# A change to a kernel

A Trainium2 kernel in raw Bass. Each change is traced through the code before it is run; then its result is given, and at the end why.

## The inputs

From the reference program:

~~~python
kernel_name = 'mk_adaln_ffn_d1_seqx_r8_79b45e'
~~~

The reference program's inputs, by name, type and shape:

~~~text
x: float32 [128, 32, 512]
itok_B_2_6: int32 [128]
L0_cond_W_gate: float32 [1376, 512]
L0_cond_W_up: float32 [1376, 512]
L0_cond_W_down: float32 [512, 1376]
L0_cond_A_gate: float32 [1, 16, 16, 512]
L0_cond_B_gate: float32 [1, 16, 1376, 16]
L0_cond_A_up: float32 [1, 16, 16, 512]
L0_cond_B_up: float32 [1, 16, 1376, 16]
L0_cond_A_down: float32 [1, 16, 16, 1376]
L0_cond_B_down: float32 [1, 16, 512, 16]
L0_ffn_weight_2bit: int32 [512, 512]
L0_ffn_weight_scale: float32 [1]
L0_ffn_bias: float32 [512]
~~~

## The kernel

This version passes the check below. Parts that the changes do not touch are left out, as marked.

~~~python
from contextlib import ExitStack
import numpy as np
import concourse.bass as bass
from concourse import mybir
F32 = mybir.dt.float32
F32R = mybir.dt.float32r
I32 = mybir.dt.int32
ALU = mybir.AluOpType
ACT = mybir.ActivationFunctionType
AX_X = mybir.AxisListType.X
P = 128
TOKENS = 4096
SEQ = 32
TILE = 256
TILES = TOKENS // TILE
BATCH = TOKENS // SEQ
ENTRIES = TILE // SEQ
SUBS = TILE // P
H = 512
KC = H // P
FF = 1376
FC = -(-FF // P)
FIRST_WIDTH = FF - (FC - 1) * P
WIDTHS = [FIRST_WIDTH] + (FC - 1) * [P]
STARTS = [sum(WIDTHS[:f]) for f in range(FC + 1)]
RANK = 16
LORAS = 16
SCALE = 0.5
PAIR = 2 * RANK
STACK = 3 * PAIR
WIDE = 2 * TILE
WIDE_TILES = TOKENS // WIDE
WIDE_ENTRIES = WIDE // SEQ
WIDE_SUBS = WIDE // P
EPS = 1e-5
AGU = 2 * KC * RANK
FIRST = 6
ROW = 2 * FF + H
PIECES = [(0, FIRST), (FIRST, FC)]
def piece_columns(piece):
# ... lines 41 to 46 stand in the diff
def wd_turn(f):
    return f + max(0, f - WQ_FROM)
def wq_turn(k):
    return WQ_FROM + 2 * k + 1
def build(nc, x_tok, x_feat, lora_index, places, pair_masks, w_gu, w_down, w_2bit, a_gu, a_down, b_rows,
          scale_col, bias_rows,
          block_mask_in, identity_in, out):
    with ExitStack() as ctx:
        def sb(name, shape, dt=F32):
            return ctx.enter_context(nc.sbuf_tensor(name, shape, dt))
        def ps(name, shape):
            return ctx.enter_context(nc.psum_tensor(name, shape, F32))
        def sem(name):
            return ctx.enter_context(nc.semaphore(name))
        wgu = sb("wgu", [P, 2, 2 * (FF - FIRST_WIDTH) * KC], F32R)
        wgu_first = sb("wgu_first", [P, 2, KC, 2, P], F32R)
        wd = sb("wd", [P, 2, FC, H], F32R)
        wq = sb("wq", [P, KC, H], F32R)
        x_raw = sb("x_raw", [P, WIDE_ENTRIES, KC * SEQ])
        a_raw = sb("a_raw", [P, ENTRIES, AGU])
        b_raw = sb("b_raw", [P, 2 * FF])
        rows = sb("rows", [P, 3 * SUBS, H])
        bias = sb("bias", [P, H])
        wscale = sb("wscale", [P, 1])
        amax = sb("amax", [P, WIDE_SUBS])
# ... lines 72 to 78 stand in the diff
        stage_d = rows[:, 4:6, :]
        ps_misc = ps("ps_misc", [P, 512])
        ps_td = ps("ps_td", [P, 512])
        with ExitStack() as general_only:
# ... lines 83 to 87 left out
            a_split = gsb("a_split", [P, 2, KC, 2 * ENTRIES * RANK])
# ... lines 89 to 102 left out
        norm = rows[:, 0:SUBS, :]
        x_res = rows[:, SUBS:2 * SUBS, :]
        out_rows = rows[:, 2 * SUBS:3 * SUBS, :]
        xw = sb("xw", [P, 2, KC, WIDE], F32R)
        bp_split = sb("bp_split", [P, 2, 2, P], F32R)
        adp_split = sb("adp_split", [P, 2, 2 * PAIR], F32R)
        first_split = sb("first_split", [P, 2, WIDE], F32R)
        actp_split = sb("actp_split", [P, 2, 2, WIDE], F32R)
        actp_full = sb("actp_full", [P, WIDE])
# ... lines 112 to 131 stand in the diff
        identity_columns = wgu_first[:, 1, 0:2, :, FIRST_WIDTH:P].rearrange("p k g c -> p (k g) c")
        block_mask = mask_columns.bitcast(F32)
        general_identity = identity_columns.bitcast(F32)
        dt_last = [dt_split, t_split[:, :, :, :].rearrange("p a g t -> p a (g t)")
                   .rearrange("p a (k t) -> p a k t", k=KC)]
        ps_last = [ps_misc[:, :], ps_gate[:, 0, :]]
        t_psum = ps_misc[:, :].rearrange("p (g t) -> p g t", g=2)
# ... lines 139 to 151 left out
        const_in = sem("const_in")
# ... lines 153 to 163 left out
        res_in = [sem(f"res{s}_in") for s in range(WIDE_SUBS)]
        stored_rows = [sem(f"stored{s}") for s in range(WIDE_SUBS)]
        x_used = sem("x_used")
# ... lines 167 to 172 stand in the diff
        wd_lo = sem("wd_lo")
        wq_ready = sem("wq_ready")
        x_hi = sem("x_hi")
# ... lines 176 to 194 left out
        amax_steps = sem("amax_steps")
        drained = sem("drained")
        rinv_ready = sem("rinv_ready")
        norm_ready = sem("norm_ready")
        dt_hi = sem("dt_hi")
        dt_lo = sem("dt_lo")
        ffn_biased = sem("ffn_biased")
        ffn_scaled = sem("ffn_scaled")
# ... lines 203 to 208 left out
        blocks_done = sem("blocks_done")
        transposed = sem("transposed")
        ffn_done = sem("ffn_done")
# ... lines 212 to 242 left out
        def plan_at(first_row, tile, e):
            half, at = divmod(e, ENTRIES // 2)
# ... lines 245 to 250 left out
        def wide_entry_at(eng, tile, e):
            return entry_at(eng, 2 * tile + e // ENTRIES, e % ENTRIES)
# ... lines 253 to 255 left out
        def load_wide_x_entry(eng, tile, e, done=x_in):
            eng.dma_start(x_raw[:, e, :], x_feat[bass.ds(wide_entry_at(eng, tile, e), 1), :, :]
                          .rearrange("a p n -> (a p) n")).then_inc(done, 16)
        def load_a(eng, idx, e, done):
            eng.dma_start(a_raw[:, e, :], a_gu[bass.ds(idx, 1), :, :].rearrange("a p n -> (a p) n")).then_inc(done, 16)
        def load_wgu(eng, f):
            at, n = chunk_gu(f)
            if f >= 2:
                eng.wait_ge(wgu_lo, f - 1)
            eng.dma_start(stage_gu[:, f % 2, 0:n], w_gu[:, at:at + n]).then_inc(wgu_in[f % 2], 16)
        def load_wd(eng, f):
            n = wd_turn(f)
            if f >= 2:
                eng.wait_ge(wd_lo, f - 1 if f <= WQ_FROM else f)
            eng.dma_start(stage_d[0:WIDTHS[f], n % 2, :], w_down[STARTS[f]:STARTS[f + 1], :]
                          ).then_inc(wd_in[n % 2], 16)
        def store(eng, tile, rows_from=(0, SEQ, 2 * SEQ, 3 * SEQ)):
            for s in range(SUBS):
                eng.wait_ge(out_ready, SUBS * tile + s + 1)
                for at in rows_from:
                    entry = entry_at(eng, tile, (s * P + at) // SEQ)
# ... lines 277 to 285 stand in the diff
            eng.wait_ge(plan_ready, 1)
            return eng.value_load(plan_flag, min_val=0, max_val=1)
        def wgu_chunk(part, f):
            if f == 0:
                return wgu_first[:, part, :, :, 0:FIRST_WIDTH]
            at, n = chunk_gu(f)
            at -= chunk_gu(1)[0]
            return wgu[:, part, at:at + n].rearrange("p (k g w) -> p k g w", k=KC, g=2)
# ... lines 294 to 297 left out
        def last_bank(s):
            return (ps_misc, pp_gate, pp_up, ps_td)[s][:, :]
        def last_dt(s):
            if s == 1:
                return tp_split[:, :, :].rearrange("p a (k t) -> p a k t", k=KC)
            if s >= 2:
                return actp_split[:, :, 3 - s, :].rearrange("p a (k t) -> p a k t", k=KC)
            return dtp_split
        block = ctx.enter_context(nc.Block())
        @block.sync
        def _(sp):
# ... lines 309 to 317 left out
            def gather_rows(dst, idx, a, b, done, first_row=0, copies=1):
                for copy in range(copies):
                    for e in range(len(idx)):
                        at = first_row + copy * PAIR + e * RANK
                        sp.dma_start(dst[at:at + RANK, :], b_rows[bass.ds(idx[e], 1), :, a:b]
                                     .rearrange("a r n -> (a r) n")).then_inc(done, 16)
# ... lines 324 to 337 left out
            def load_residual(tile):
                for e in range(ENTRIES):
                    s, at = e * SEQ // P, e * SEQ % P
                    sp.dma_start(x_res[at:at + SEQ, s, :], x_tok[bass.ds(entry_at(sp, tile, e), 1), :, :]
                                 .rearrange("a t n -> (a t) n")).then_inc(xres_in, 16)
            def load_wq(k):
# ... lines 344 to 348 left out
                sp.dma_start(stage_d[:, n % 2, :].bitcast(I32), w_2bit[:, k, :]).then_inc(wd_in[n % 2], 16)
            def general_program():
# ... lines 351 to 354 left out
                sp.dma_start(bd_raw[:, TILE:TILE + P], identity_in).then_inc(mask_in, 16)
# ... lines 356 to 374 left out
                sp.dma_start(wscale[:, :], scale_col).then_inc(const_in, 16)
                sp.dma_start(bias[:, :], bias_rows).then_inc(const_in, 16)
# ... lines 377 to 427 left out
            def load_mask(tile, mask, done):
                run = sp.value_load(plan_run[:, bass.ds(tile, 1)], min_val=0, max_val=WIDE_ENTRIES)
                sp.dma_start(mask, pair_masks[bass.ds(run, 1), :, :].rearrange("a p n -> (a p) n")
                             ).then_inc(done, 16)
            def gather_pair_bd(idx):
                gather_rows(bdp_raw, idx, 2 * FF, ROW, bd_in)
            def load_wide_residual(tile, s):
                if not (isinstance(tile, int) and tile == 0):
                    sp.wait_ge(stored_rows[s], 16 * 4 * tile)
                for at in range(0, P, SEQ):
# ... lines 438 to 443 stand in the diff
                idx = pair_loras(0)
                load_mask(0, mask_gu, mask_gu_in)
                gather_b(idx, 0, 2)
# ... lines 447 to 451 left out
                load_wd(sp, 3)
                gather_ad(adp_raw, idx, 1)
                gather_pair_bd(idx)
# ... lines 455 to 461 stand in the diff
                load_wd(sp, 5)
                load_wide_x(1, 0, 6)
                load_wgu(sp, 7)
# ... lines 465 to 469 left out
                load_wide_x(1, 12, WIDE_ENTRIES)
# ... lines 471 to 486 left out
                sp.wait_ge(bd_ready, 1)
                gather_pair_bd(idx)
                rows_used(1, 1)
# ... lines 490 to 497 stand in the diff
                    sp.wait_ge(a_ready, tile)
                    gather_a(idx)
                    sp.wait_ge(t_masked, tile)
                    load_mask(tile, mask_gu, mask_gu_in)
                    sp.wait_ge(td_masked, tile - 1)
# ... lines 503 to 521 stand in the diff
                        load_wide_residual(WIDE_TILES - 1, s - 1)
                load_wide_residual(WIDE_TILES - 1, WIDE_SUBS - 1)
                for s in range(WIDE_SUBS):
                    store_wide(sp, WIDE_TILES - 1, s, (0, SEQ))
                for s in range(WIDE_SUBS):
                    sp.wait_ge(stored_rows[s], 16 * 4 * WIDE_TILES)
# ... lines 528 to 539 left out
        def _(pool):
# ... lines 541 to 552 left out
            def split_bd(tile):
                if not (isinstance(tile, int) and tile == 0):
                    pool.wait_ge(blocks_done, SUBS * tile)
# ... lines 556 to 567 left out
            def place_mask_and_identity():
                pool.wait_ge(mask_in, 32)
                for columns, at in ((mask_columns, 0), (identity_columns, TILE)):
                    n = columns.shape[1]
                    pool.tensor_tensor(columns, bd_raw[:, at:at + n * SEQ].rearrange("p (e t) -> p e t", t=SEQ),
                                       ones[:, :, None].to_broadcast([P, n, SEQ]), ALU.mult).then_inc(mask_ready, 1)
# ... lines 574 to 595 left out
            def split_pair_bd(tile):
                if not (isinstance(tile, int) and tile == 0):
                    pool.wait_ge(blocks_done, WIDE_SUBS * tile)
                pool.wait_ge(bd_in, 16 * 2 * (tile + 1))
                pool.tensor_tensor(wd[STACK:P, 0, 0, :], bdp_raw, ones[STACK:P, :].to_broadcast([PAIR, H]), ALU.mult
                                   ).then_inc(bd_hi, 1)
                pool.wait_ge(bd_hi, tile + 1)
                pool.tensor_tensor(wd[STACK:P, 1, 0, :], bdp_raw, wd[STACK:P, 0, 0, :].bitcast(F32), ALU.subtract
                                   ).then_inc(bd_ready, 1)
                pool.wait_ge(bd_ready, tile + 1)
            def add_bias_to_residual(tile):
                for s in range(WIDE_SUBS):
                    pool.wait_ge(res_in[s], 16 * 4 * (tile + 1))
                    pool.tensor_tensor(res_rows(s), res_rows(s), bias[:, :], ALU.add).then_inc(res_biased, 1)
# ... lines 610 to 616 stand in the diff
                    pool.wait_ge(a_ready, tile + 2)
                    split_pair_bd(tile)
                add_bias_to_residual(WIDE_TILES - 2)
                pool.wait_ge(res_biased, WIDE_SUBS * (WIDE_TILES - 1))
                split_pair_bd(WIDE_TILES - 1)
                add_bias_to_residual(WIDE_TILES - 1)
# ... lines 623 to 631 left out
        def _(act):
            def split_hi_wgu(f):
                act.wait_ge(wgu_in[f % 2], 16 * (f // 2 + 1))
                nc.scalar.activation(wgu_chunk(0, f), stage_gu_chunk(f), ACT.Copy).then_inc(wgu_hi, 1)
            def split_hi_wd(f):
                w, n = WIDTHS[f], wd_turn(f)
                act.wait_ge(wd_in[n % 2], 16 * (n // 2 + 1))
                nc.scalar.activation(wd[0:w, 0, f, :], stage_d[0:w, n % 2, :], ACT.Copy).then_inc(wd_hi, 1)
            def split_hi_b(tile, f):
                w = WIDTHS[f]
                at = 2 * STARTS[f]
# ... lines 643 to 650 left out
            def drain_down(tile, s):
                act.wait_ge(blocks_done, SUBS * tile + s + 1)
                nc.scalar.activation(norm[:, s, :], ps_down[:, s, :], ACT.Copy).then_inc(drained, 1)
            def normalise(tile, s, source):
                act.wait_ge(rinv_ready, SUBS * tile + s + 1)
                nc.scalar.activation(norm[:, s, :], source[:, s, :], ACT.Copy, scale=rinv[:, s:s + 1]
                                     ).then_inc(norm_ready, 1)
            def split_hi_transposed(tile, s, ps_block, dt=dt_split):
                act.wait_ge(transposed, SUBS * tile + s + 1)
                if dt is dt_split and (s > 0 or not (isinstance(tile, int) and tile == 0)):
                    act.wait_ge(ffn_done, SUBS * tile + s)
                nc.scalar.activation(dt[:, 0, :, :], ps_block.rearrange("p (k t) -> p k t", k=KC),
                                     ACT.Copy).then_inc(dt_hi, 1)
            def split_hi_t(tile):
                act.wait_ge(t_masked, tile + 1)
                nc.scalar.activation(t_split[:, 0, :, :], t_psum, ACT.Copy).then_inc(t_hi, 1)
# ... lines 667 to 684 left out
            def run_tile(tile, first):
                if first:
                    act.wait_ge(a_in, 16 * ENTRIES)
                    for k in range(KC):
                        nc.scalar.activation(a_split_chunk(0, k), a_raw_chunk(k, ENTRIES), ACT.Copy).then_inc(a_hi, 1)
# ... lines 690 to 692 left out
                nc.scalar.activation(xs_split(0), x_by_chunk, ACT.Copy).then_inc(x_hi, 1)
# ... lines 694 to 738 left out
            def hi_x(tile, k):
                act.wait_ge(x_used, KC * tile - KC + k + 1)
                nc.scalar.activation(xw_split(0)[:, k], xw_by_chunk[:, k], ACT.Copy).then_inc(x_hi, 1)
            def hi_first_x(half):
                e = half * ENTRIES
                act.wait_ge(x_half_in if half else x_in, 16 * ENTRIES)
                for k in (0, 2):
                    nc.scalar.activation(xw_split(0)[:, k:k + 2, e:e + ENTRIES], xw_by_chunk[:, k:k + 2, e:e + ENTRIES],
                                         ACT.Copy).then_inc(x_hi, 1)
            def hi_b(tile, f):
                w = WIDTHS[f]
                at = 2 * STARTS[f]
# ... lines 751 to 758 left out
            def hi_t(tile):
                act.wait_ge(t_masked, tile + 1)
                for first_row, done in ((2 * PAIR, t_hi), (0, t_hi_again)):
                    nc.scalar.activation(tp_split[first_row:first_row + PAIR, :, :], t_full, ACT.Copy
                                         ).then_inc(done, 1)
            def copy_td_part(tile):
                act.wait_ge(td_done, FC * (tile + 1))
                nc.scalar.activation(td_lo_part, ps_td[PAIR:2 * PAIR, :], ACT.Copy).then_inc(td_copied, 1)
            def hi_td(tile):
                act.wait_ge(td_masked, tile + 1)
                nc.scalar.activation(first_split[STACK:P, 0, :], td_full, ACT.Copy).then_inc(td_hi, 1)
            def silu(tile, f):
                w = WIDTHS[f]
                act.wait_ge(gate_done, FC * tile + f + 1)
                if not (isinstance(tile, int) and tile == 0 and f == 0):
                    act.wait_ge(act_lo, FC * tile + f)
                source = ps_misc if f == 1 else pp_gate
                nc.scalar.activation(actp_full[0:w, :], source[0:w, :], ACT.Silu).then_inc(silu_done, 1)
            def hi_act(tile, f):
                w = WIDTHS[f]
                act.wait_ge(act_done, FC * tile + f + 1)
                if f == 0:
                    if not (isinstance(tile, int) and tile == 0):
                        act.wait_ge(blocks_done, WIDE_SUBS * tile)
                    target = first_split[0:w, 0, :]
                else:
                    if f >= 3:
                        act.wait_ge(down_done, (FC - 1) * tile + f - 2)
                    elif not (isinstance(tile, int) and tile == 0):
# ... lines 788 to 800 stand in the diff
                    nc.scalar.activation(a_pair_chunk(0, k), a_raw_chunk(k, 2), ACT.Copy).then_inc(a_hi, 1)
                hi_first_x(0)
                load_wide_x_entry(act, 0, WIDE_ENTRIES - 2, x_half_in)
                load_wide_x_entry(act, 0, WIDE_ENTRIES - 1, x_half_in)
# ... lines 805 to 828 left out
            def next_tile(tile):
                act.wait_ge(x_in, 16 * WIDE_ENTRIES * tile + 16 * ENTRIES)
                for k in range(KC):
                    hi_x(tile, k)
                hi_act(tile - 1, FC - 1)
                hi_b(tile, 0)
                hi_b(tile, 1)
                copy_td_part(tile - 1)
# ... lines 837 to 849 stand in the diff
                    if f < FC - 1:
                        hi_b(tile, f + 1)
# ... lines 852 to 869 stand in the diff
                first_tile()
                with act.Fori(1, WIDE_TILES) as tile:
                    next_tile(tile)
                last_rows()
            act.wait_ge(ones_ready, 1)
            nc.scalar.activation(rinv[:, 0:1], ones[:, :], ACT.Silu)
# ... lines 876 to 889 left out
        def _(dve):
            def split_lo_wgu(f):
                dve.wait_ge(wgu_hi, f + 1)
                nc.vector.tensor_tensor(wgu_chunk(1, f), stage_gu_chunk(f), wgu_chunk(0, f).bitcast(F32),
                                        ALU.subtract).then_inc(wgu_lo, 1)
            def split_lo_wd(f):
                w, n = WIDTHS[f], wd_turn(f)
                dve.wait_ge(wd_hi, f + 1)
                nc.vector.tensor_tensor(wd[0:w, 1, f, :], stage_d[0:w, n % 2, :], wd[0:w, 0, f, :].bitcast(F32),
                                        ALU.subtract).then_inc(wd_lo, 1)
# ... lines 900 to 904 left out
            def split_lo_b(tile, f):
                w = WIDTHS[f]
                at = 2 * STARTS[f]
# ... lines 908 to 912 left out
            def split_ad(tile, f):
# ... lines 914 to 922 left out
                nc.vector.tensor_tensor(lo, raw, hi.bitcast(F32), ALU.subtract).then_inc(ad_ready, 1)
            def block_scales(tile, s, source):
                done = 2 * (SUBS * tile + s)
                if source is ps_down:
                    dve.wait_ge(blocks_done, SUBS * tile + s + 1)
                else:
                    dve.wait_ge(drained, SUBS * tile + s + 1)
                nc.vector.tensor_reduce(amax[:, s:s + 1], source[:, s, :], AX_X, ALU.max,
                                        apply_absolute_value=True).then_inc(amax_steps, 1)
                dve.wait_ge(amax_steps, done + 1)
                nc.vector.tensor_scalar(amax[:, s:s + 1], amax[:, s:s + 1], EPS, None, ALU.max
                                        ).then_inc(amax_steps, 1)
                dve.wait_ge(amax_steps, done + 2)
                nc.vector.reciprocal(rinv[:, s:s + 1], amax[:, s:s + 1]).then_inc(rinv_ready, 1)
                nc.vector.tensor_tensor(ascale[:, s:s + 1], amax[:, s:s + 1], wscale[:, :], ALU.mult
                                        ).then_inc(ffn_scaled, 1)
            def split_lo_transposed(tile, s, ps_block, dt=dt_split):
                dve.wait_ge(dt_hi, SUBS * tile + s + 1)
                nc.vector.tensor_tensor(dt[:, 1, :, :], ps_block.rearrange("p (k t) -> p k t", k=KC),
                                        dt[:, 0, :, :].bitcast(F32), ALU.subtract).then_inc(dt_lo, 1)
# ... lines 943 to 948 left out
            def split_lo_t(tile):
                dve.wait_ge(t_hi, tile + 1)
                nc.vector.tensor_tensor(t_split[:, 1, :, :], t_psum, t_split[:, 0, :, :].bitcast(F32),
                                        ALU.subtract).then_inc(t_lo, 1)
            def mask_down_lora(tile):
                dve.wait_ge(td_done, FC * (tile + 1))
                td_entries = td_psum.rearrange("p (e t) -> p e t", e=ENTRIES)
                nc.vector.tensor_tensor(td_entries, td_entries, block_mask, ALU.mult).then_inc(td_masked, 1)
            def split_lo_down_lora(tile):
# ... lines 958 to 960 left out
                nc.vector.tensor_tensor(td_split[:, 1, :], td_psum, td_split[:, 0, :].bitcast(F32),
                                        ALU.subtract).then_inc(td_ready, 1)
            def scale_and_bias(tile, s, ps_block):
                dve.wait_ge(xres_in, 16 * ENTRIES * (tile + 1))
                dve.wait_ge(ffn_scaled, SUBS * (tile + 1))
                dve.wait_ge(ffn_done, SUBS * tile + s + 1)
                nc.vector.scalar_tensor_tensor(out_rows[:, s, :], ps_block, ascale[:, s:s + 1], bias[:, :],
                                               ALU.mult, ALU.add).then_inc(ffn_biased, 1)
            def gate_times_up(tile, f):
# ... lines 970 to 972 left out
                nc.vector.tensor_tensor(act_full[0:w, f % 2, :], ps_up[0:w, f % 2, 0:TILE],
                                        act_full[0:w, f % 2, :], ALU.mult).then_inc(act_done, 1)
# ... lines 975 to 1085 left out
            def lo_x(tile, k):
                dve.wait_ge(x_hi, KC * tile + k + 1)
                nc.vector.tensor_tensor(xw_split(1)[:, k], xw_by_chunk[:, k], xw_split(0)[:, k].bitcast(F32),
                                        ALU.subtract).then_inc(x_lo, 1)
# ... lines 1090 to 1097 left out
            def lo_b(tile, f):
                w = WIDTHS[f]
                at = 2 * STARTS[f]
# ... lines 1101 to 1105 left out
            def ad(tile, f):
# ... lines 1107 to 1116 left out
                nc.vector.tensor_tensor(lo, raw, hi.bitcast(F32), ALU.subtract).then_inc(ad_ready, 1)
# ... lines 1118 to 1123 left out
            def lo_t(tile):
                dve.wait_ge(t_hi, tile + 1)
                nc.vector.tensor_tensor(tp_split[PAIR:2 * PAIR, :, :], t_full,
                                        tp_split[2 * PAIR:STACK, :, :].bitcast(F32), ALU.subtract).then_inc(t_lo, 1)
            def mask_td(tile):
# ... lines 1129 to 1132 left out
                nc.vector.tensor_tensor(td_full, td_full, mask_d, ALU.mult).then_inc(td_masked, 1)
            def lo_td(tile):
                dve.wait_ge(td_hi, tile + 1)
                nc.vector.tensor_tensor(first_split[STACK:P, 1, :], td_full,
                                        first_split[STACK:P, 0, :].bitcast(F32), ALU.subtract).then_inc(td_ready, 1)
            def multiply(tile, f):
                w = WIDTHS[f]
                dve.wait_ge(silu_done, FC * tile + f + 1)
                dve.wait_ge(up_done, FC * tile + f + 1)
                nc.vector.tensor_tensor(actp_full[0:w, :], up_bank(tile, f)[0:w, :], actp_full[0:w, :], ALU.mult
                                        ).then_inc(act_done, 1)
            def lo_act(tile, f):
                w = WIDTHS[f]
                dve.wait_ge(act_hi, FC * tile + f + 1)
# ... lines 1147 to 1168 stand in the diff
                dve.wait_ge(ffn_done, WIDE_SUBS * tile + s + 1)
                nc.vector.scalar_tensor_tensor(res_rows(s), ps_block, ascale[:, s:s + 1], res_rows(s),
                                               ALU.mult, ALU.add).then_inc(out_ready, 1)
            def first_tile():
                for k in range(KC):
                    dve.wait_ge(a_hi, k + 1)
                    last = nc.vector.tensor_tensor(a_pair_chunk(1, k), a_raw_chunk(k, 2),
                                                   a_pair_chunk(0, k).bitcast(F32), ALU.subtract)
# ... lines 1177 to 1194 left out
                for f in range(2, FC):
                    if f < FC - 2:
                        split_lo_wgu(f + 2)
                    multiply(0, f)
                    if f < FC - 1:
                        lo_b(0, f + 1)
                        lo_act(0, f)
                        ad(0, f)
# ... lines 1203 to 1209 stand in the diff
                lo_x(tile, 2)
                lo_x(tile, 3)
                lo_act(tile - 1, FC - 1)
# ... lines 1213 to 1215 left out
                mask_pair_t(tile)
                mask_td(tile - 1)
                lo_t(tile)
# ... lines 1219 to 1241 stand in the diff
                tile = WIDE_TILES - 1
                lo_act(tile, FC - 1)
# ... lines 1244 to 1254 stand in the diff
                first_tile()
                with dve.Fori(1, WIDE_TILES) as tile:
                    next_tile(tile)
# ... lines 1258 to 1267 left out
        def _(pe):
# ... lines 1269 to 1302 left out
            def project_lora(ps_out, f, g, done):
# ... lines 1304 to 1307 left out
                last.then_inc(done, 1)
# ... lines 1309 to 1334 left out
            def down(tile, f, first):
# ... lines 1336 to 1338 left out
                elif f == 0:
                    pe.wait_ge(drained, SUBS * tile)
# ... lines 1341 to 1345 left out
            def lora_b_down(tile):
                pe.wait_ge(bd_ready, tile + 1)
                pe.wait_ge(td_ready, tile + 1)
                for s in range(SUBS):
# ... lines 1350 to 1352 left out
                    last.then_inc(blocks_done, 1)
            def transpose_block(tile, s, ps_block):
                pe.wait_ge(norm_ready, SUBS * tile + s + 1)
# ... lines 1356 to 1456 left out
            def lora_b(ps_out, f, g, done):
                w = WIDTHS[f]
                nc.tensor.matmul(ps_out[0:w, :], bp_split[0:STACK, f % 2, g, 0:w], tp_split[0:STACK, g, :],
                                 start=False, stop=True, skip_group_check=(f == 0)).then_inc(done, 1)
# ... lines 1461 to 1466 left out
            def td(tile, f):
# ... lines 1468 to 1470 left out
                for part in ((HI, LO) if f == 0 else (LO, HI)):
                    m = 2 * PAIR if part == HI else PAIR
                    source = first_split[0:w, part, :] if f == 0 else actp_split[0:w, part, f % 2, :]
                    last = nc.tensor.matmul(ps_td[0:m, :], adp_split[0:w, f % 2, 0:m], source,
                                            start=(f == 0 and part == HI), stop=(f == FC - 1 and part == HI))
# ... lines 1476 to 1502 stand in the diff
                    for k in range(KC):
                        last = nc.tensor.matmul(ps_block, dt[:, part, k, :], wq[:, k, :],
                                                start=(part == HI and k == 0), stop=(part == LO and k == KC - 1))
                last.then_inc(ffn_done, 1)
            def rest_of_tile(tile, first):
                for f in range(2, FC):
# ... lines 1509 to 1521 left out
                        pe.wait_ge(wd_lo, f)
                    wide_down(tile, f - 1)
# ... lines 1524 to 1536 stand in the diff
                chunk_main(ps_misc, 1, 0)
                chunk_main(up_bank(0, 1), 1, 1)
                lora_b_both(0, 0, pp_gate, pp_up)
                lora_b_both(0, 1, ps_misc, up_bank(0, 1))
                rest_of_tile(0, True)
            def next_tile(tile):
# ... lines 1543 to 1550 left out
                lora_b_both(tile, 1, ps_misc, pp_up)
                rest_of_tile(tile, False)
            def pair_program():
                warm_up()
                first_tile()
                with pe.Fori(1, WIDE_TILES) as tile:
                    next_tile(tile)
                tile = WIDE_TILES - 1
                td(tile, FC - 1)
# ... lines 1560 to 1569 stand in the diff
            with pe.If(flag == 1):
                pair_program()
            with pe.Else():
                general_program()
def kernel(x, itok_B_2_6, L0_cond_W_gate, L0_cond_W_up, L0_cond_W_down, L0_cond_A_gate, L0_cond_B_gate,
# ... lines 1575 to 1579 left out
    x_tok = a(x).reshape(BATCH, SEQ, H)
# ... lines 1581 to 1623 left out
~~~

## The check

Each version is built for the chip and then run in the instruction-level simulator with its race detector on. The run must end, and the outputs must be finite and agree with the reference within bounds. A version can fail by a data race, a semaphore race, a deadlock, NaN or inf, wrong values, a read of memory that it has not written, or a refusal by the build. The simulator fills memory that was never written with NaN and refuses most reads of bytes that still belong to an earlier tile.

## Change 1, to the kernel above

~~~diff
--- before.py
+++ after.py
@@ -41,6 +41,7 @@
     a, b = PIECES[piece]
     return 2 * STARTS[a], 2 * STARTS[b]
 WARM_UP = 24
+MAXIMA_STEPS = 9
 PLAN_COLUMNS_STEP = 8
 PLAN_ORDER_STEP = 9
 WQ_FROM = FC - KC
@@ -72,7 +73,7 @@
         ones = sb("ones", [P, 1])
         rinv = sb("rinv", [P, WIDE_SUBS])
         ascale = sb("ascale", [P, WIDE_SUBS])
-        plan = sb("plan", [P, BATCH // 2 + WIDE_TILES + 1], I32)
+        plan = sb("plan", [P, BATCH // 2 + WIDE_TILES + 1 + 8], I32)
         plan_run = plan[0:1, BATCH // 2:BATCH // 2 + WIDE_TILES]
         plan_flag = plan[0:1, BATCH // 2 + WIDE_TILES:BATCH // 2 + WIDE_TILES + 1]
         stage_gu = rows[:, 0:4, :].rearrange("p (s a) h -> p s (a h)", s=2)
@@ -112,20 +113,27 @@
         tp_split = sb("tp_split", [P, 2, WIDE], F32R)
         more_rows = sb("more_rows", [P, 2, H])
         dtp_split = sb("dtp_split", [P, 2, KC, P], F32R)
-        pp_down = ps("pp_down", [P, WIDE_SUBS, 512])
+        maxima = sb("maxima", [P, 7 * WIDE_ENTRIES])
+        pp_down = ps("pp_down", [P, KC, WIDE])
         pp_gate = ps("pp_gate", [P, 512])
         pp_up = ps("pp_up", [P, 512])
         free_a_raw = a_raw[:, 2:, :].rearrange("p e n -> p (e n)")
         adp_raw = free_a_raw[:, 0:2 * FC * RANK].rearrange("p (e n) -> p e n", e=2)
-        pair_identity = free_a_raw[:, 2 * FC * RANK:2 * FC * RANK + P]
+        group_max = maxima[:, 0:WIDE_ENTRIES]
+        by_group = maxima[0:SEQ, WIDE_ENTRIES:5 * WIDE_ENTRIES].rearrange("p (g c) -> p g c", g=KC)
+        token_max = maxima[0:SEQ, 5 * WIDE_ENTRIES:6 * WIDE_ENTRIES]
+        token_rinv = maxima[:, 6 * WIDE_ENTRIES:7 * WIDE_ENTRIES]
         t_full = b_raw[2 * PAIR:STACK, 0:2 * WIDE].rearrange("p (g t) -> p g t", g=2)
         bdp_raw = b_raw[STACK:P, 0:H]
         mask_gu = b_raw[STACK:P, H:H + WIDE]
         mask_d = b_raw[STACK:P, 2 * H:2 * H + WIDE]
         td_full = b_raw[STACK:P, 3 * H:3 * H + WIDE]
         td_lo_part = b_raw[STACK:P, 4 * H:4 * H + WIDE]
-        def norm_rows(s):
-            return rows[:, s, :]
+        hidden = rows[:, 0:KC, :]
+        def scratch_columns(tile, n):
+            if isinstance(tile, int) and tile == WIDE_TILES - 1:
+                return x_raw[:, n * KC:(n + 1) * KC, :].rearrange("p e n -> p (e n)")
+            return more_rows[:, n, :]
         def res_rows(s):
             return rows[:, 4 + s, :] if s < 2 else more_rows[:, s - 2, :]
         mask_columns = wgu_first[:, 0, :, :, FIRST_WIDTH:P].rearrange("p k g c -> p (k g) c")
@@ -167,6 +175,7 @@
         wgu_in = [sem(f"wgu{n}_in") for n in range(2)]
         wd_in = [sem(f"wd{n}_in") for n in range(2)]
         stored = sem("stored")
+        scratch_free = sem("scratch_free")
         wgu_hi = sem("wgu_hi")
         wgu_lo = sem("wgu_lo")
         wd_hi = sem("wd_hi")
@@ -277,9 +286,9 @@
                     eng.dma_start(out[bass.ds(entry, 1), :, :].rearrange("a t n -> (a t) n"),
                                   out_rows[at:at + SEQ, s, :]).then_inc(stored, 16)
         def store_wide(eng, tile, s, rows_from=(0, SEQ, 2 * SEQ, 3 * SEQ)):
+            entries = [wide_entry_at(eng, tile, (s * P + at) // SEQ) for at in rows_from]
             eng.wait_ge(out_ready, WIDE_SUBS * tile + s + 1)
-            for at in rows_from:
-                entry = wide_entry_at(eng, tile, (s * P + at) // SEQ)
+            for at, entry in zip(rows_from, entries):
                 eng.dma_start(out[bass.ds(entry, 1), :, :].rearrange("a t n -> (a t) n"),
                               res_rows(s)[at:at + SEQ, :]).then_inc(stored_rows[s], 16)
         def pair_flag(eng):
@@ -438,6 +447,13 @@
                     e = (s * P + at) // SEQ
                     sp.dma_start(res_rows(s)[at:at + SEQ, :], x_tok[bass.ds(wide_entry_at(sp, tile, e), 1), :, :]
                                  .rearrange("a t n -> (a t) n")).then_inc(res_in[s], 16)
+            def residual_behind_scratch(tile):
+                entries = [wide_entry_at(sp, tile, e) for e in range(2 * P // SEQ, WIDE_ENTRIES)]
+                sp.wait_ge(norm_ready, KC * tile + KC)
+                for n, entry in enumerate(entries):
+                    s, at = 2 + n * SEQ // P, n * SEQ % P
+                    sp.dma_start(res_rows(s)[at:at + SEQ, :], x_tok[bass.ds(entry, 1), :, :]
+                                 .rearrange("a t n -> (a t) n")).then_inc(res_in[s], 16)
             def pair_program():
                 for e in range(ENTRIES, WIDE_ENTRIES - 2):
                     load_wide_x_entry(sp, 0, e, x_half_in)
@@ -455,7 +471,6 @@
                 load_wgu(sp, 5)
                 load_wd(sp, 4)
                 load_mask(0, mask_d, mask_d_in)
-                sp.dma_start(pair_identity, identity_in).then_inc(const_in, 16)
                 sp.dma_start(wscale[:, :], scale_col).then_inc(const_in, 16)
                 sp.dma_start(bias[:, :], bias_rows).then_inc(const_in, 16)
                 load_wgu(sp, 6)
@@ -490,8 +505,9 @@
                 gather_b(idx, 1, 2)
                 gather_ad(adp_raw, idx, 1)
                 sp.wait_ge(wq_ready, KC)
-                for s in range(WIDE_SUBS):
+                for s in range(2):
                     load_wide_residual(0, s)
+                sp.sem_inc(scratch_free, 1)
                 with sp.Fori(2, WIDE_TILES) as tile:
                     idx = pair_loras(tile)
                     load_wide_x(tile)
@@ -503,19 +519,24 @@
                     load_mask(tile - 1, mask_d, mask_d_in)
                     sp.wait_ge(bd_ready, tile)
                     gather_pair_bd(idx)
+                    residual_behind_scratch(tile - 2)
                     store_wide(sp, tile - 2, 0)
                     rows_used(tile, 0)
                     gather_ad(adp_raw, idx, 0)
                     gather_b(idx, 0, 2)
                     for s in range(1, WIDE_SUBS):
                         store_wide(sp, tile - 2, s)
-                        load_wide_residual(tile - 1, s - 1)
-                    load_wide_residual(tile - 1, WIDE_SUBS - 1)
+                        if s <= 2:
+                            load_wide_residual(tile - 1, s - 1)
+                    for s in (2, 3):
+                        sp.wait_ge(stored_rows[s], 16 * 4 * (tile - 1))
+                    sp.sem_inc(scratch_free, 1)
                     rows_used(tile, 1)
                     gather_b(idx, 1, 2)
                     gather_ad(adp_raw, idx, 1)
                 sp.wait_ge(td_masked, WIDE_TILES - 1)
                 load_mask(WIDE_TILES - 1, mask_d, mask_d_in)
+                residual_behind_scratch(WIDE_TILES - 2)
                 for s in range(WIDE_SUBS):
                     store_wide(sp, WIDE_TILES - 2, s)
                     if s > 0:
@@ -610,7 +631,7 @@
             def pair_program():
                 split_pair_bd(0)
                 split_pair_a(1)
-                pool.wait_ge(const_in, 48)
+                pool.wait_ge(const_in, 32)
                 with pool.Fori(1, WIDE_TILES - 1) as tile:
                     add_bias_to_residual(tile - 1)
                     split_pair_a(tile + 1)
@@ -788,13 +809,15 @@
                         act.wait_ge(down_done, (FC - 1) * tile + f - 2)
                     target = actp_split[0:w, 0, f % 2, :]
                 nc.scalar.activation(target, actp_full[0:w, :], ACT.Copy).then_inc(act_hi, 1)
-            def normalise_rows(tile, s, source):
-                act.wait_ge(rinv_ready, WIDE_SUBS * tile + s + 1)
-                nc.scalar.activation(norm_rows(s), source, ACT.Copy, scale=rinv[:, s:s + 1]).then_inc(norm_ready, 1)
-            def hi_transposed(tile, s, ps_block, dt):
-                act.wait_ge(transposed, WIDE_SUBS * tile + s + 1)
-                nc.scalar.activation(dt[:, 0, :, :], ps_block.rearrange("p (k t) -> p k t", k=KC),
-                                     ACT.Copy).then_inc(dt_hi, 1)
+            def drain(tile, h):
+                act.wait_ge(blocks_done, KC * tile + h + 1)
+                nc.scalar.activation(hidden[:, h, :], pp_down[:, h, :], ACT.Copy).then_inc(drained, 1)
+            def hi_norm(tile, s, dt):
+                last = isinstance(tile, int) and tile == WIDE_TILES - 1
+                act.wait_ge(norm_ready, KC * tile + (s + 1 if last else KC))
+                if s > 0 and not last:
+                    act.wait_ge(ffn_done, WIDE_SUBS * tile + s)
+                nc.scalar.activation(dt[:, 0, :, :], hidden[:, :, s * P:(s + 1) * P], ACT.Copy).then_inc(dt_hi, 1)
             def first_tile():
                 act.wait_ge(first_a_in, 32)
                 for k in range(KC):
@@ -837,13 +860,11 @@
                 hi_t(tile)
                 hi_td(tile - 1)
                 silu(tile, 0)
+                for s in range(WIDE_SUBS):
+                    drain(tile - 1, s)
+                hi_act(tile, 0)
+                silu(tile, 1)
                 hi_b(tile, 2)
-                normalise_rows(tile - 1, 0, pp_down[:, 0, :])
-                hi_act(tile, 0)
-                normalise_rows(tile - 1, 1, pp_down[:, 1, :])
-                normalise_rows(tile - 1, 2, pp_down[:, 2, :])
-                silu(tile, 1)
-                normalise_rows(tile - 1, 3, pp_down[:, 3, :])
                 hi_act(tile, 1)
                 for f in range(2, FC):
                     silu(tile, f)
@@ -852,18 +873,16 @@
                     if f < FC - 1:
                         hi_act(tile, f)
                     if f in (2, 4, 6, 8):
-                        s = f // 2 - 1
-                        hi_transposed(tile - 1, s, ps_misc[:, :], dtp_split)
+                        hi_norm(tile - 1, f // 2 - 1, dtp_split)
             def last_rows():
                 tile = WIDE_TILES - 1
                 hi_act(tile, FC - 1)
                 copy_td_part(tile)
                 hi_td(tile)
+                for h in range(KC):
+                    drain(tile, h)
                 for s in range(WIDE_SUBS):
-                    normalise_rows(tile, s, pp_down[:, s, :])
-                    if s > 0:
-                        hi_transposed(tile, s - 1, last_bank(s - 1), last_dt(s - 1))
-                hi_transposed(tile, WIDE_SUBS - 1, last_bank(WIDE_SUBS - 1), last_dt(WIDE_SUBS - 1))
+                    hi_norm(tile, s, last_dt(s))
                 for s in range(WIDE_SUBS):
                     store_wide(act, tile, s, (2 * SEQ, 3 * SEQ))
             def pair_program():
@@ -1147,22 +1166,50 @@
                 hi, lo = (first_split[0:w, part, :] if f == 0 else actp_split[0:w, part, f % 2, :]
                           for part in range(2))
                 nc.vector.tensor_tensor(lo, actp_full[0:w, :], hi.bitcast(F32), ALU.subtract).then_inc(act_lo, 1)
-            def scales(tile, s):
-                done = 2 * (WIDE_SUBS * tile + s)
-                dve.wait_ge(blocks_done, WIDE_SUBS * tile + s + 1)
-                nc.vector.tensor_reduce(amax[:, s:s + 1], pp_down[:, s, :], AX_X, ALU.max,
-                                        apply_absolute_value=True).then_inc(amax_steps, 1)
-                dve.wait_ge(amax_steps, done + 1)
-                nc.vector.tensor_scalar(amax[:, s:s + 1], amax[:, s:s + 1], EPS, None, ALU.max
-                                        ).then_inc(amax_steps, 1)
-                dve.wait_ge(amax_steps, done + 2)
-                nc.vector.reciprocal(rinv[:, s:s + 1], amax[:, s:s + 1]).then_inc(rinv_ready, 1)
-                nc.vector.tensor_tensor(ascale[:, s:s + 1], amax[:, s:s + 1], wscale[:, :], ALU.mult
-                                        ).then_inc(ffn_scaled, 1)
-            def lo_transposed(tile, s, ps_block, dt):
+            def maxima_step(tile, n, instruction):
+                instruction.then_inc(amax_steps, 1)
+                dve.wait_ge(amax_steps, MAXIMA_STEPS * tile + n)
+            def feature_maxima(tile):
+                over_chunks, turned = scratch_columns(tile, 0), scratch_columns(tile, 1)
+                if not (isinstance(tile, int) and tile == WIDE_TILES - 1):
+                    dve.wait_ge(scratch_free, tile + 1)
+                dve.wait_ge(drained, KC * tile + KC)
+                maxima_step(tile, 1, nc.vector.tensor_reduce(over_chunks, hidden.rearrange("p h t -> p t h"), AX_X,
+                                                             ALU.max, apply_absolute_value=True))
+                maxima_step(tile, 2, nc.vector.transpose(turned, over_chunks))
+                maxima_step(tile, 3, nc.vector.tensor_reduce(group_max, turned.rearrange("p (c i) -> p c i", i=SEQ),
+                                                             AX_X, ALU.max))
+            def token_maxima(tile):
+                for g in range(KC):
+                    last = nc.vector.tensor_copy(by_group[:, g, :], group_max[g * SEQ:(g + 1) * SEQ, :])
+                maxima_step(tile, 4, last)
+                maxima_step(tile, 5, nc.vector.tensor_reduce(token_max, by_group.rearrange("p g c -> p c g"), AX_X,
+                                                             ALU.max))
+                maxima_step(tile, 6, nc.vector.tensor_scalar(token_max, token_max, EPS, None, ALU.max))
+                for g in range(KC):
+                    last = nc.vector.reciprocal(token_rinv[g * SEQ:(g + 1) * SEQ, :], token_max)
+                maxima_step(tile, 7, last)
+            def row_scales(tile):
+                for g in range(KC):
+                    nc.vector.tensor_scalar(ascale[g * SEQ:(g + 1) * SEQ, :], token_max[:, g:WIDE_ENTRIES:KC],
+                                            wscale[0:SEQ, :], None, ALU.mult).then_inc(ffn_scaled, 1)
+            def spread_rinv(tile):
+                over_rows, turned = scratch_columns(tile, 0), scratch_columns(tile, 1)
+                maxima_step(tile, 8, nc.vector.tensor_copy(turned.rearrange("p (c i) -> p c i", i=SEQ),
+                                                           token_rinv.unsqueeze(2).to_broadcast([P, WIDE_ENTRIES, SEQ])))
+                maxima_step(tile, 9, nc.vector.transpose(over_rows, turned))
+            def normalise_chunk(tile, h):
+                nc.vector.tensor_tensor(hidden[:, h, :], hidden[:, h, :], scratch_columns(tile, 0), ALU.mult
+                                        ).then_inc(norm_ready, 1)
+            def normalise_last(tile, s):
+                by_token = scratch_columns(tile, 0)[:, s * P:(s + 1) * P]
+                nc.vector.tensor_tensor(hidden[:, :, s * P:(s + 1) * P], hidden[:, :, s * P:(s + 1) * P],
+                                        by_token.unsqueeze(1).to_broadcast([P, KC, P]), ALU.mult
+                                        ).then_inc(norm_ready, 1)
+            def lo_norm(tile, s, dt):
                 dve.wait_ge(dt_hi, WIDE_SUBS * tile + s + 1)
-                nc.vector.tensor_tensor(dt[:, 1, :, :], ps_block.rearrange("p (k t) -> p k t", k=KC),
-                                        dt[:, 0, :, :].bitcast(F32), ALU.subtract).then_inc(dt_lo, 1)
+                nc.vector.tensor_tensor(dt[:, 1, :, :], hidden[:, :, s * P:(s + 1) * P], dt[:, 0, :, :].bitcast(F32),
+                                        ALU.subtract).then_inc(dt_lo, 1)
             def finish_rows(tile, s, ps_block):
                 dve.wait_ge(res_biased, WIDE_SUBS * tile + s + 1)
                 dve.wait_ge(ffn_scaled, WIDE_SUBS * (tile + 1))
@@ -1203,7 +1250,7 @@
                     split_lo_wd(f)
                     if f >= WQ_FROM:
                         convert_wq(f - WQ_FROM)
-                dve.wait_ge(const_in, 48)
+                dve.wait_ge(const_in, 32)
             def next_tile(tile):
                 lo_x(tile, 0)
                 lo_x(tile, 1)
@@ -1219,23 +1266,26 @@
                 lo_td(tile - 1)
                 ad(tile, 0)
                 multiply(tile, 0)
+                lo_act(tile, 0)
+                multiply(tile, 1)
                 lo_b(tile, 2)
-                scales(tile - 1, 0)
-                scales(tile - 1, 1)
-                lo_act(tile, 0)
-                scales(tile - 1, 2)
-                scales(tile - 1, 3)
-                multiply(tile, 1)
                 lo_act(tile, 1)
                 ad(tile, 1)
+                feature_maxima(tile - 1)
                 for f in range(2, FC):
                     multiply(tile, f)
                     if f < FC - 1:
                         lo_b(tile, f + 1)
                         lo_act(tile, f)
                         ad(tile, f)
+                    if f == 2:
+                        token_maxima(tile - 1)
+                        spread_rinv(tile - 1)
+                        for h in range(KC):
+                            normalise_chunk(tile - 1, h)
+                        row_scales(tile - 1)
                     if f in (2, 4, 6, 8):
-                        lo_transposed(tile - 1, f // 2 - 1, ps_misc[:, :], dtp_split)
+                        lo_norm(tile - 1, f // 2 - 1, dtp_split)
                     if f in (3, 5, 7, 9):
                         finish_rows(tile - 1, f // 2 - 1, ps_misc[:, :])
             def last_rows():
@@ -1244,11 +1294,15 @@
                 ad(tile, FC - 1)
                 mask_td(tile)
                 lo_td(tile)
+                feature_maxima(tile)
+                token_maxima(tile)
+                spread_rinv(tile)
+                normalise_last(tile, 0)
                 for s in range(WIDE_SUBS):
-                    scales(tile, s)
-                    if s > 0:
-                        lo_transposed(tile, s - 1, last_bank(s - 1), last_dt(s - 1))
-                lo_transposed(tile, WIDE_SUBS - 1, last_bank(WIDE_SUBS - 1), last_dt(WIDE_SUBS - 1))
+                    if s < WIDE_SUBS - 1:
+                        normalise_last(tile, s + 1)
+                    lo_norm(tile, s, last_dt(s))
+                row_scales(tile)
                 for s in range(WIDE_SUBS):
                     finish_rows(tile, s, last_bank(s))
             def pair_program():
@@ -1476,27 +1530,21 @@
                 last.then_inc(td_done, 1)
             def wide_down(tile, f):
                 w = WIDTHS[f]
-                for s in range(WIDE_SUBS):
+                for h in range(KC):
                     if f == 1 and not (isinstance(tile, int) and tile == 0):
-                        pe.wait_ge(norm_ready, WIDE_SUBS * tile - WIDE_SUBS + s + 1)
+                        pe.wait_ge(drained, KC * tile - KC + h + 1)
                     for n, (ap, wp) in enumerate(PASSES):
-                        last = nc.tensor.matmul(pp_down[:, s, :], actp_split[0:w, ap, f % 2, s * P:(s + 1) * P],
-                                                wd[0:w, wp, f, :], start=(f == 1 and n == 0), stop=False)
+                        last = nc.tensor.matmul(pp_down[:, h, :], wd[0:w, wp, f, h * P:(h + 1) * P],
+                                                actp_split[0:w, ap, f % 2, :], start=(f == 1 and n == 0), stop=False)
                 last.then_inc(down_done, 1)
             def down_first_and_lora(tile):
                 pe.wait_ge(bd_ready, tile + 1)
                 pe.wait_ge(td_ready, tile + 1)
-                for s in range(WIDE_SUBS):
+                for h in range(KC):
                     for n, (ap, wp) in enumerate(PASSES):
-                        last = nc.tensor.matmul(pp_down[:, s, :], first_split[:, ap, s * P:(s + 1) * P],
-                                                wd[:, wp, 0, :], start=False, stop=(n == 2))
+                        last = nc.tensor.matmul(pp_down[:, h, :], wd[:, wp, 0, h * P:(h + 1) * P],
+                                                first_split[:, ap, :], start=False, stop=(n == 2))
                     last.then_inc(blocks_done, 1)
-            def transposes(tile, s, ps_block):
-                pe.wait_ge(norm_ready, WIDE_SUBS * tile + s + 1)
-                for k in range(KC):
-                    last = nc.tensor.transpose(ps_block[:, k * P:(k + 1) * P], norm_rows(s)[:, k * P:(k + 1) * P],
-                                               pair_identity)
-                last.then_inc(transposed, 1)
             def ffn(tile, s, ps_block, dt):
                 pe.wait_ge(dt_lo, WIDE_SUBS * tile + s + 1)
                 for part in (HI, LO):
@@ -1524,13 +1572,11 @@
                     if first and f == FC - 1:
                         pe.wait_ge(wd_lo, FC)
                         pe.wait_ge(wq_ready, KC)
-                    if not first and f in (2, 4, 6, 8):
+                    if not first and f in (3, 5, 7, 9):
                         s = f // 2 - 1
                         if s > 0:
                             pe.wait_ge(out_ready, WIDE_SUBS * tile - WIDE_SUBS + s)
-                        transposes(tile - 1, s, ps_misc[:, :])
-                    if not first and f in (3, 5, 7, 9):
-                        ffn(tile - 1, f // 2 - 1, ps_misc[:, :], dtp_split)
+                        ffn(tile - 1, s, ps_misc[:, :], dtp_split)
             def first_tile():
                 first_main_by_halves()
                 pe.wait_ge(wgu_lo, 2)
@@ -1560,10 +1606,7 @@
                 wide_down(tile, FC - 1)
                 down_first_and_lora(tile)
                 for s in range(WIDE_SUBS):
-                    transposes(tile, s, last_bank(s))
-                    if s > 0:
-                        ffn(tile, s - 1, last_bank(s - 1), last_dt(s - 1))
-                ffn(tile, WIDE_SUBS - 1, last_bank(WIDE_SUBS - 1), last_dt(WIDE_SUBS - 1))
+                    ffn(tile, s, last_bank(s), last_dt(s))
             pe.wait_ge(plan_steps, PLAN_COLUMNS_STEP)
             nc.tensor.matmul(ps_plan, plan_columns, one_hot, start=True, stop=True).then_inc(plan_gathered, 1)
             flag = pair_flag(pe)
~~~

### Trace

1. Hunks in order.
   - `MAXIMA_STEPS` is added and `plan` grows by 8 columns.
   - `maxima` [P,112] is added and `pp_down` becomes [P,KC,WIDE]. `pair_identity` goes. The views `hidden` (rows 0..3) and `scratch_columns` (`more_rows`, or `x_raw` for tile 7) arrive.
   - Semaphore `scratch_free` is added, and `store_wide` reads its entries before its wait.
   - SP: `residual_behind_scratch` is added. Tile 0 preloads only residuals 0 and 1, `scratch_free` is incremented, and loop residuals 2 and 3 move.
   - Pool and DVE: `const_in` 48 becomes 32.
   - ACT: `drain` and `hi_norm` replace normalise and transpose splits.
   - DVE: maxima, `row_scales`, `spread_rinv`, normalise and `lo_norm` are added, and the order around f=0 and f=1 changes.
   - PE: down matmuls have swapped operands, the transposes go, and `ffn` stays at f=3,5,7,9.

2. Constants: KC=4, WIDE=512, WIDE_TILES=8, WIDE_SUBS=4, WIDE_ENTRIES=16, FC=11. The growth is 448 + 32 bytes per partition. The allocations in left-out lines prevent a full total. PSUM stays at 4 banks for `pp_down`.

3. Down product: is the orientation consistent? The stationary operand is `wd[0:w, wp, f, h * P:(h + 1) * P]`, [w,128]. The moving operand is `actp_split[0:w, ap, f % 2, :]`, [w,512]. The output `pp_down[:, h, :]` is 128 features by 512 tokens, one bank of 2 KiB. Start occurs only at f=1 in each bank. `ffn` contracts `dt[:, part, k, :]` with `wq[:, k, :]`, both with features of chunk k on partitions, and `hi_norm` copies `hidden[:, :, s*P:(s+1)*P]` in that order. It agrees.

4. Maxima: does the block transpose give per-token values? Step 1 leaves [feature, token]. The Trainium skill's VectorE page says the DVE transpose works on independent 32×32 blocks, so `turned[32g+i, 32c+j]` is feature 32g+j of token 32c+i. Step 3 yields `group_max[32g+i, c]`, and steps 4 and 5 give `token_max[i, c]`. `row_scales` writes `ascale[32g+i, s]` from column g+4s, token 128s+32g+i, which is correct. `spread_rinv` sends `rinv[i,c]` to column 32c+i on every partition. The values match the old ones.

5. Same-engine hazards on DVE: each of steps 1 to 9 increments `amax_steps` and waits 9·tile+n, and the four copies and four reciprocals increment on the last in a FIFO engine. `finish_rows` waits `ffn_scaled` at 4(tile+1), and `row_scales` increments four times. Nothing is left open there.

6. `hidden` overwrite: `drain(T-1,h)` waits `blocks_done`. PE reached that after `ffn(T-2,3)`, which waited `dt_lo`, so `lo_norm(T-2,3)` had read. PE's rewrite of `pp_down[:, h, :]` waits `drained` at 4(T-1)+h+1. Both are ordered.

7. `norm_ready` is incremented 4 times per tile. `hi_norm` waits 4·tile+4, and 28+s+1 in the last tile, matching `normalise_last`. `dtp_split` reuse is guarded by `ffn_done` at 4·tile+s.

8. `scratch_free`: 1 before the SP loop plus 6 in iterations 2..7 gives 7. DVE needs tile+1 for tiles 0..6, that is 1..7. Iteration t adds its increment after the stores of tile t-2, so the counts fit, provided that SP gets through its iterations.

9. Does SP get through iteration 2? Its order is: `load_wide_x(tile)`, `sp.wait_ge(a_ready, tile)`, `t_masked`, `td_masked`, then `sp.wait_ge(bd_ready, tile)` with tile=2, `gather_pair_bd(idx)`, and only then `residual_behind_scratch(tile - 2)`, that is tile 0. So the loads of residuals 2 and 3 of tile 0 stand behind `bd_ready >= 2`.

10. Who raises `bd_ready` to 2? In `split_pair_bd`, one increment per call on the lo subtraction (`bd_hi` is separate). Pool's pair program calls `split_pair_bd(0)` first, giving 1. The second call is inside `with pool.Fori(1, WIDE_TILES - 1) as tile:` at tile=1, whose order is `add_bias_to_residual(tile - 1)`, `split_pair_a(tile + 1)`, `pool.wait_ge(a_ready, tile + 2)`, `split_pair_bd(tile)`. So `add_bias_to_residual(0)` comes before `split_pair_bd(1)`.

11. What does `add_bias_to_residual(0)` need? For s=0..3 it waits `pool.wait_ge(res_in[s], 16 * 4 * (tile + 1))`, i.e. 64. For s=0,1 the preload `for s in range(2): load_wide_residual(0, s)` supplies 4 entries × 16. For s=2 the old preload `range(WIDE_SUBS)` supplied it, but now nothing does before `residual_behind_scratch(0)`. The other printed increments of `res_in[2]` come from `load_wide_residual`. Its loop call is now limited by `if s <= 2`, reaching index 1 at most, and its tail call concerns tile 7.

12. The circle: Pool stops at `res_in[2] >= 64`. SP, sole printed issuer of that load, stops at `bd_ready >= 2`. Pool alone can raise `bd_ready`, after the wait it is stopped in. `split_bd` belongs to the general program, so it cannot help. Could left-out lines break this? Lines 471 to 486 precede `sp.wait_ge(bd_ready, 1)` and were right with the old preload of all four. An extra load there would have overcounted `res_in`. The circle holds on every schedule.

13. Do the other engines matter? DVE can pass `scratch_free >= 1` and normalise tile 0, so `norm_ready` reaches 4, yet SP never arrives at that wait. DVE then stops in `finish_rows(0, ...)` at `res_biased`, and PE follows at `out_ready`. Once in the circle nobody gets out.

14. Does the pair branch run? It depends on `plan_flag`, whose calculation is left out. The changes point to the drawn input taking it. With flag 0 the general program is nearly untouched and would pass.

15. Remaining: `const_in` has two DMAs, 32, in agreement. The last tile's `x_raw` scratch was last read by `lo_x(7)` and has no later load. `residual_behind_scratch` holds eight entry values at once, and the register limit is not stated, a small build risk.

16. Weighing: values, counts and buffers mostly close. The certain fault is the Pool–SP circle at the first loop iteration, `res_in[2]` against `bd_ready` 2. The forecast is a hang, met before any output of tile 0 is stored.

Verdict before the run: it deadlocks (chance of passing: 5 in 100).

### Result

The version deadlocked.

~~~text
DeadlockException: Deadlock detected!
simulate(): machine quiescent with 35 timeline(s) still parked — deadlock:
  core 0 I-4737: parked on SemWait { wait: SyncWait { sync_type: semaphore, id: 128, ant_name: Some("res2_in"), wait_mode: sem_ge_reg, wait_value: None, wait_reg: Some("Pool_tmp_4730") }, receive_overhead_ns: 35 }
  core 0 I-5362: parked on SemWait { wait: SyncWait { sync_type: semaphore, id: 163, ant_name: Some("act_done"), wait_mode: sem_ge_reg, wait_value: None, wait_reg: Some("Activation_tmp_5352") }, receive_overhead_ns: 4 }
  core 0 I-6420: parked on SemWait { wait: SyncWait { sync_type: semaphore, id: 125, ant_name: Some("res_biased"), wait_mode: sem_ge_reg, wait_value: None, wait_reg: Some("DVE_tmp_6400") }, receive_overhead_ns: 11 }
  core 0 I-8087: parked on SemWait { wait: SyncWait { sync_type: semaphore, id: 151, ant_name: Some("b_lo"), wait_mode: sem_ge_reg, wait_value: None, wait_reg: Some("PE_tmp_8084") }, receive_overhead_ns: 29 }
[cut]
~~~

## Trying a fix

Steps 9 to 12 of the trace found this fault: I-4737 is Pool, parked on `res2_in` in `add_bias_to_residual(0)`, ahead of `split_pair_bd(1)`; I-6420 waits on `res_biased`. The list is cut. Pool must raise `bd_ready` to `tile + 1` before waiting for the residuals of `tile - 1`.

~~~diff
--- before.py
+++ after.py
@@ -634,8 +634,8 @@
                 pool.wait_ge(const_in, 32)
                 with pool.Fori(1, WIDE_TILES - 1) as tile:
-                    add_bias_to_residual(tile - 1)
                     split_pair_a(tile + 1)
                     pool.wait_ge(a_ready, tile + 2)
                     split_pair_bd(tile)
+                    add_bias_to_residual(tile - 1)
                 add_bias_to_residual(WIDE_TILES - 2)
                 pool.wait_ge(res_biased, WIDE_SUBS * (WIDE_TILES - 1))
~~~

In Pool iteration p, `split_pair_bd(p)` now raises `bd_ready` to p + 1, so SP iteration p + 1 reaches `residual_behind_scratch(p - 1)`. `add_bias_to_residual(p - 1)` follows and needs just those loads. The tail has no `bd_ready` wait in SP, so its order stands. All counts stay. The risks are a wait in the left-out `split_pair_a` that leaned on the old order, and a race or wrong value that the hang hid; both look moderate. Chance of passing: 80 in 100.

The patched version passed the check.

The run confirms that Pool's new order opens the circle; the patched version was not run on a chip. The patch cures the fault and keeps the change. The bias addition gives up its place ahead of `split_pair_a` and `split_pair_bd`. The forecast's "needs just those loads" is too narrow: `res_in[0]` and `res_in[1]` are also awaited, and `load_wide_residual` feeds them. Its remark on `split_pair_a` concerned left-out lines.

## Why change 1 failed

The rule comes from the code: waits that engines take in program order must not form a cycle. The earlier kernel had the same order of Pool calls and the same SP wait on `bd_ready`, but preloaded all four residuals of tile 0 before the loop, so Pool's bias addition for tile 0 did not depend on that wait. For a later tile its loads stood behind a `bd_ready` count that Pool had already raised in its iteration before; the change put residuals 2 and 3 one SP iteration later, behind the next count. A chip would hang too, since the Trainium skill's page on debugging hangs lists unsatisfiable semaphore waits as a usual cause; not run there.

The trace in hindsight. Steps 9 to 12 were the deciding ones, and they hold.

Step 13 is false in one part. It says "PE follows at `out_ready`"; the message shows PE parked on `b_lo`. With `res_biased` at 2, DVE passes s=0 and s=1 and stops in `finish_rows(0, 2)` at f=7 of tile 1, before the later `lo_b` calls. The DVE half of the step, `res_biased`, was right.

Step 7 is too broad on `dtp_split`: `hi_norm` has no `ffn_done` wait for s=0 or in the last tile. For s=0 the order comes through `norm_ready`, `drained` and `blocks_done`, which PE raises after the previous tile's last `ffn`; in the last tile s=1 to 3 use other buffers.

Step 14 rested on the left-out `plan_flag`; the parked `res2_in`, whose printed waits belong to the pair program, settles that branch. Step 12 inferred the content of left-out lines, and the result agrees. The build risk in step 15 did not occur. The patched version passed, so the hang hid no second fault that the check finds.

To carry over. When a load is moved from before a loop to a place behind a wait in that loop, list who raises the awaited semaphore and check that this engine does not first wait for the moved load, directly or through another engine, starting with the first trip.
